# A change to a kernel

A Trainium2 kernel in raw Bass. Each change is traced through the code before it is run; then its result is given, and at the end why.

## The inputs

From the reference program:

~~~python
kernel_name = 'mk_decoder_postln_d1_seqx_r4_f1f54d'
~~~

The reference program's inputs, by name, type and shape:

~~~text
x: float32 [2, 512, 1024]
ctx_4096: float32 [2, 1024, 1024]
L0_attn_qkv_w: float32 [12288, 1024]
L0_attn_out_w: float32 [1024, 4096]
L0_attn_gate_w: float32 [4096, 1024]
L0_attn_norm_w: float32 [4096]
L0_xattn_x1_scale: float32 [1]
L0_xattn_x1_zp: float32 [1]
L0_xattn_x2_scale: float32 [1]
L0_xattn_x2_zp: float32 [1]
L0_ffn_up: float32 [16, 64, 256]
L0_ffn_down: float32 [16, 256, 64]
L0_ffn_perm: int32 [1024]
~~~

## The kernel

This version passes the check below. Parts that the changes do not touch are left out, as marked.

~~~python
# ... lines 1 to 6 stand in the diff
I32 = mybir.dt.int32
ALU = mybir.AluOpType
ACT = mybir.ActivationFunctionType
P = 128
B, S, D = 2, 512, 1024
KT = D // P
ST = S // P
H, HD = 32, 128
GH = 2
NG = H // GH
HT = S // 2
CTX = 1024
FH, FD, FM = 16, 64, 256
FP = FH * FD // P
HALF = 512
W_SCALE = 64.0
# ... lines 23 to 27 left out
LAYER_IDX, N_LAYERS = 1, 32
NSTAGE = 5
NH = 8
F_SCALE = 16.0
NX = 6
QT = KT // 2
# ... lines 34 to 36 left out
G_BLOCK = {0: 0, 2: 1, 3: 2, 1: 3}
# ... lines 38 to 47 left out
STAGGER = (1, 1)
# ... lines 49 to 57 stand in the diff
     "acc", "ctx_scaled", "ctx_clamped", "row_mm", "row", "norm_mm", "norm_var", "norm_eps", "norm_rstd",
     "resid", "stats", "aggr", "var_eps", "rstd", "shift", "normed", "q1_scaled", "q1_clamped", "q1_n", "q1_tmm",
# ... lines 60 to 67 stand in the diff
    + [f"gathered{b}_{p}" for b in range(B) for p in range(FP)]
)
HELD = ("held", 0)
# ... lines 71 to 77 stand in the diff
BESIDE_KV = {
    "p1": "a0 s2",
# ... lines 80 to 94 left out
        self.slots, self.free_at, self.at = list(slots), free_at, 0
    def take(self):
        assert any(self.free_at[slot] is not HELD for slot in self.slots)
        while self.free_at[self.slots[self.at]] is HELD:
            self.at = (self.at + 1) % len(self.slots)
        slot, self.at = self.slots[self.at], (self.at + 1) % len(self.slots)
        token, self.free_at[slot] = self.free_at[slot], HELD
        return slot, slot, token
    def give(self, slot, token):
        self.free_at[slot] = token
    def join(self, other):
        self.slots += other.slots
class Plan:
    def __init__(self):
        self.steps, self.value = [], {}
        self.bank_free = [None] * 8
        self.ring, self.main_ring, self.aring = (Ring(r, self.bank_free) for r in (range(3), range(3, 7), range(7, 8)))
# ... lines 112 to 122 left out
        self.sig_at, self.sig_free = 0, [None, None]
# ... lines 124 to 135 stand in the diff
        self.h_free, self.h_at = [None] * NH, 0
# ... lines 137 to 140 left out
    def tick(self, name, by=1):
        self.value[name] = self.value.get(name, 0) + by
        return name, self.value[name]
    def add(self, kind, **fields):
        fields["kind"] = kind
        self.steps.append(fields)
        return fields
    def load(self, b, s):
        i, slot, free = self.raw.take()
# ... lines 150 to 163 left out
        _, b, i = item["what"]
# ... lines 165 to 173 left out
        slot = self.loads % 2
# ... lines 175 to 177 left out
        self.unsplit.append(dict(what=what, slot=slot, landed=landed))
# ... lines 179 to 190 left out
        lo = self.tick("w_lo")
# ... lines 192 to 202 left out
        lo = self.tick("w_lo")
# ... lines 204 to 219 left out
        lo = self.tick("w_lo")
# ... lines 221 to 227 left out
        block, x, bank = PRODUCTS[i]
        free = {1: self.bank_free[0], 7: self.bank_free[2], 2: self.t_seeded, 6: self.t_seeded, 5: self.t_u3,
                4: self.t_u3, 3: self.t_c22}[i]
# ... lines 231 to 233 left out
        mm = self.t_mm[i] = self.tick("prod_mm")
# ... lines 235 to 252 left out
        place, sign = ((0, 1.0), (1, 1.0), (2, -1.0), (None, -1.0))[r]
# ... lines 254 to 259 left out
    def gate_out(self, r):
        done, place, sign = self.result(r)
# ... lines 262 to 264 left out
    def silu(self, done, place, sign, dst, dst_free):
        st = self.add("silu", done=done, place=place, sign=sign, silu=self.tick("silu"),
                      dst=dst, free=dst_free if isinstance(dst_free, list) else [dst_free], slot=self.late_slot,
                      hi=self.tick("qkv_hi"))
        return st["silu"], self.tick("qkv_lo")
    def qk_out(self, which, r):
# ... lines 271 to 302 stand in the diff
        self.release(place, lo)
        self.qk_done[("k", r // 2, b)] = lo
        self.add("v_turn_late", b=b, r=r, slot=self.late_slot, ready=lo, free=max(self.v_hl_free))
        turned = self.tick(f"v_late{b}", 32)
        if r == 1:
            self.v_done[b] = [[turned]] * GH
    def v_out(self, r):
        done, place, sign = self.result(r)
        silu, lo = self.silu(done, place, sign, ("v_unit", r), self.s_free if r == 2 else self.vo_free)
        self.release(place, lo)
        self.add("v_turn", r=r, ready=lo, free=max(self.v_hl_free))
        self.v_turned[r] = self.tick(f"v_turned{r}", 16)
        if r == 2:
# ... lines 316 to 322 stand in the diff
    def part_v(self, v, part):
# ... lines 324 to 326 left out
        before = (v["free"][0], v["free"][1], v.get("copied"), v.get("sub"))[part]
        mm = self.tick("v_mm")
# ... lines 329 to 340 left out
    def end_v(self, v, half):
# ... lines 342 to 348 stand in the diff
        self.part_v(v, 0)
# ... lines 350 to 354 left out
    def scores(self, n, unit, whole=False):
# ... lines 356 to 367 stand in the diff
    def attend(self, n, unit, whole=False):
        h, b = n * GH + unit // 2, unit % 2
        i, bank, free = self.aring.take()
        gi = self.sig_at % 2
        self.sig_at += 1
        st = self.add("attend", h=h, b=b, bank=bank, free=free, s=self.s_ready, v=self.v_done[b][h % GH], gi=gi,
                      mm=self.tick("attend_mm"), sq_free=self.sig_free[gi], sq=self.tick("sq"), ssq_before=self.ssq_done,
# ... lines 375 to 380 stand in the diff
            self.rate_free[h % GH] = st["inter"]
            self.q_read = st["mm"]
        self.s_free = st["mm"]
        self.v_hl_free[b] = st["mm"]
        self.ssq_done = self.sig_free[gi] = self.tick("ssq")
        self.attended = dict(bank=bank, i=i, sq=st["sq"])
# ... lines 387 to 390 left out
    def gated(self, n, unit):
        h, b, bank = n * GH + unit // 2, unit % 2, self.attended["bank"]
        blocked = n < N_BLOCKED
        self.add("gated", h=h, b=b, bank=bank, sq=self.attended["sq"], gate=self.gate_done[h % GH], unit=unit,
                 blocked=blocked, free=[self.scores_mm[1 if unit < 2 else 3]] if blocked else [])
        done = self.gate_free[h % GH] = self.g_unit[unit] = self.tick("gated")
        if not blocked:
            done = self.split_block(G_BLOCK[unit], ("bank", bank), done)
        self.aring.give(self.attended["i"], done)
# ... lines 400 to 402 left out
        after = {S3: [self.g_unit[0], self.g_unit[1], self.g_done.get(0)], S2: [self.g_unit.get(3), self.g_done.get(S3)],
                 S1: [self.g_unit.get(3), self.g_summed], S4: [self.g_done.get(1), self.g_summed]}[block]
# ... lines 405 to 407 left out
        self.split_block(block, ("unit", {S3: 0, S2: 0, S1: 1, S4: 2}[block]), self.g_sums[block])
# ... lines 409 to 414 stand in the diff
        before = {1: free[0], 7: free[2], 2: read.get("seed"), 6: read.get("seed"), 5: read.get("u2"), 4: read.get("p7"),
# ... lines 416 to 421 left out
        st = self.add("out_stage", n=n, s=s, stage=stage, products=products, banks=at["banks"], seed_free=free[1], adds=[])
        if stage == 0:
            read["seed"] = self.tick("out_seeded")
        def add(place, b, half, mm):
            key = (b, s, half)
            st["adds"].append(dict(place=place, b=b, half=half, mm=mm, before=self.acc_done.get(key)))
            self.acc_done[key] = self.tick("acc")
            return self.acc_done[key]
# ... lines 430 to 440 left out
    def out(self, n, b, s, half):
        i, bank, free = self.main_ring.take()
        st = self.add("out", n=n, b=b, s=s, half=half, bank=bank, free=free, w=self.vo_ready[1] if n < NG - 1 else self.late_ready,
                      gated=max(self.g_done[G_BLOCK[i * B + b]] for i in range(GH)), mm=self.tick("out_mm"),
                      before=self.acc_done.get((b, s, half)))
        self.acc_done[(b, s, half)] = self.tick("acc")
        self.main_ring.give(bank, self.acc_done[(b, s, half)])
        for i in range(GH):
            self.g_free[G_BLOCK[i * B + b]] = st["mm"]
        if n < NG - 1:
# ... lines 451 to 457 stand in the diff
            self.add("rate", h=n * GH + g, what=what, free=self.rate_free[g])
            self.rate_ready[g] = self.tick(f"rate_in{g}", 16)
# ... lines 460 to 463 left out
        st = self.add("context_row", b=b, ready=self.ctx_done[b], row_free=self.row_free[b], parts=[])
        for _ in range(2):
# ... lines 466 to 474 left out
        st = self.add("normalise", b=b, s=s, rstd=("rstd", self.steps_rstd(b, s)), shift=self.tick("shift"))
# ... lines 476 to 479 left out
        i, bank, free = self.ring.take()
        st = self.add("row_scale", b=b, s=s, bank=bank, free=free, ssq=self.ssq_done, mm=self.tick("norm_mm"),
                      var=self.tick("norm_var"))
# ... lines 483 to 486 left out
        st = self.add("residual", b=b, s=s, slot=j, rs=rs, landed=landed, acc=max(self.acc_done[(b, s, i)] for i in range(2)))
        done = self.tick("resid")
# ... lines 489 to 491 left out
        j, slot, free = self.raw.take()
        st = self.add("quantise", b=b, s=s, slot=slot, free=free, x=x1, scaled=self.tick("q1_scaled"),
                      clamped=self.tick("q1_clamped"), dst_free=self.q1n_free[(b, s % 2)])
# ... lines 495 to 497 left out
        i, bank, free = self.ring.take()
        st = self.add("q1_transpose", b=b, s=s, bank=bank, free=free, q1n=q1n, mm=self.tick("q1_tmm"),
                      dst_free=self.q1t_free[(b, s % 2)])
# ... lines 501 to 506 left out
        i, bank, free = self.ring.take()
        st = self.add("row_sum", b=b, s=s, bank=bank, free=free, q1t=q1t, ctx=self.ctx_done[b],
                      mm=self.tick("rsum_mm"), rsum=self.tick("rsum"), row=self.row_done[b])
        self.ring.give(i, st["rsum"])
        rowed = self.tick("rowed")
        st = self.add("ctx_product", b=b, s=s, rowed=rowed, parts=[])
        for _ in range(2):
# ... lines 514 to 521 left out
        j, slot, free = self.raw.take()
        st = self.add("x2_store", b=b, s=s, slot=slot, free=free, x2=x2, parts=[])
        for _ in range(2):
# ... lines 525 to 534 left out
        to_sum, to_add, begun, totals, done = [], [], [], [], []
# ... lines 536 to 622 left out
        st = self.add("last_stats", b=b, banks=[t[1] for t in totals], sum1=done[0], sum2=done[1], mean=self.tick("mean"),
                      spread=[self.tick("mean_spread") for _ in range(ST)], mean2=self.tick("mean2"),
                      var=self.tick("var"), var_c=self.tick("var_c"))
# ... lines 626 to 649 left out
def product_pair(plan, kind, n, slots, order=(1, 7, 2, 6, 5, 4, 3), b=None, put_off=()):
# ... lines 651 to 677 left out
def main_part(plan):
# ... lines 679 to 749 left out
    for n in range(1, NG):
        last, stashing = n == NG - 1, n <= B * KT // 2
        def score(i):
            return lambda: plan.scores(n - 1, UNITS[i])
        def attend(i):
            return lambda: plan.attend(n - 1, UNITS[i])
        def gated(i):
            return lambda: plan.gated(n - 1, UNITS[i])
        def stages(*steps):
            return [lambda step=step: plan.out_stage(n - 1, step // 4, step % 4) for step in steps]
        def out(*js):
            return [lambda j=j: plan.out(n - 1, j // 8, j // 2 % 4, j % 2) for j in js]
        def part(i):
            return lambda: split_pair(i)
        def gate(r):
# ... lines 765 to 771 stand in the diff
            return lambda: plan.turn_keys(g)
        def units(i):
            return [lambda: plan.split_unit(i)] if blocked else []
# ... lines 775 to 777 left out
            return [lambda: plan.split_sum(block)] if blocked else []
# ... lines 779 to 787 stand in the diff
        })
# ... lines 789 to 811 left out
        product_pair(plan, "k", n, {
            "p1": stages(4) + stages(5) + ([stash] if stashing else []),
# ... lines 814 to 822 stand in the diff
            "p1": stages(12) + [turn(1), part(1)],
            "p7": stages(13) + [part(2)],
# ... lines 825 to 833 left out
    plan.late_units_free = plan.pair_slot_free[late]
# ... lines 835 to 838 left out
    plan.first_mm = dict(plan.t_mm)
# ... lines 840 to 842 left out
    for slot in range(NSTAGE):
        plan.raw.free_at[slot] = plan.tmp_free if slot == 4 else plan.pair_slot_free[slot // 2]
# ... lines 845 to 847 left out
    plan.ring = plan.main_ring
# ... lines 849 to 868 left out
        free = [max(plan.v_hl_free), ("rowed", plan.value["rowed"])]
        plan.h_free[:] = [free] * 4 + [[plan.g_free[i]] for i in range(4)]
        plan.sum_free[1] = [plan.q1n_free[(0, 0)], plan.q1n_free[(0, 1)]]
# ... lines 872 to 875 left out
        plan.ring = plan.main_ring = Ring(range(7), plan.bank_free)
# ... lines 877 to 894 left out
    plan = Plan()
# ... lines 896 to 898 left out
class Chip:
    def __init__(self, nc, stack, dram):
        def sb(name, shape, dt):
            return stack.enter_context(nc.sbuf_tensor(name, shape, dt))
        self.dram = dram
        self.sem = {n: stack.enter_context(nc.semaphore(n)) for n in SEMAPHORES}
# ... lines 905 to 910 left out
        self.units = {name: sb(f"{name}_units", [P, GH, 2, B, S], F16) for name in ("q", "k")}
        self.gates = sb("gate_units", [P, GH, B, S], F32)
        self.sig32 = [sb(f"sig32_{i}", [P, S], F32) for i in range(2)]
        self.s7 = sb("p7_copy", [P, S], F32)
        self.s_kt = sb("scores_keys", [P, 7 * S], F16)
        self.v_hl = sb("v_split", [P, 2, 2, B, 2, GH, HD], F16)
        self.g = sb("gated_split", [P, 7, 2, S], F16)
        self.decay_sb = [sb(f"decay_sb{i}", [P, S], F32) for i in range(2)]
        self.ssq = sb("ssq", [P, B, S], F32)
        self.nw_sb = sb("norm_w_sb", [P, H], F32)
        self.ident32 = sb("ident32", [P, P], F32)
# ... lines 922 to 931 stand in the diff
        self.stats = late[:, 3 * P:3 * P + 12].rearrange("p (h k) -> p h k", h=2)
# ... lines 933 to 970 left out
        self.banks = [stack.enter_context(nc.psum_tensor(f"bank{i}", [P, HALF], F32)) for i in range(8)]
# ... lines 972 to 990 left out
        src = self.sums_pair[:, :] if part == 2 else self.raw_pair[:, slot, blocks]
# ... lines 992 to 998 left out
        src = self.sums_pair[:, :] if part == 2 else self.raw_pair[:, slot, blocks]
# ... lines 1000 to 1003 left out
        src = self.raw_pair[:, slot, 2 * part:2 * part + 2].rearrange("p c m -> p (c m)")
# ... lines 1005 to 1017 left out
        first, last = slice(0, QT), slice(QT, KT)
# ... lines 1019 to 1022 left out
    def placed(self, place):
        return self.s7[:, :] if place is None else self.banks[place][:, :]
    def split_targets(self, st):
        dst = st["dst"]
        if dst[0] == "kv":
            _, b, r = dst
# ... lines 1029 to 1032 left out
    def split_target(self, dst):
        if dst[0] == "v":
            return [self.v_hl[:, dst[2], n, dst[1]].rearrange("p i g d -> p (i g d)") for n in range(2)]
        if dst[0] == "v_unit":
            return [self.v_units[dst[1]][:, n * S:(n + 1) * S] for n in range(2)]
# ... lines 1038 to 1046 stand in the diff
        return self.small[:, st["b"] * ST + st["s"]]
# ... lines 1048 to 1054 stand in the diff
    if token is not None:
        engine.wait_ge(sem[token[0]], token[1])
def sync_program(sp, c, plan):
    sem = c.sem
    for st in plan.steps:
        kind = st["kind"]
        if kind == "load":
            until(sp, sem, st["free"])
            sp.dma_start(c.raw[st["slot"]][:, :], c.dram["x_n"][st["b"], st["s"]]).then_inc(sem[f"raw_in{st['slot']}"], 16)
        elif kind == "ffn_load":
            until(sp, sem, st["free"])
            sp.dma_start({"up": c.up_sb, "down": c.down_sb}[st["name"]], c.dram[st["name"]]).then_inc(sem["ffn_in"], 16)
        elif kind == "decay":
            slot = st["h"] % 2
            for token in st["free"]:
                until(sp, sem, token)
            sp.dma_start(c.decay_sb[slot][:, 0:st["width"]], c.dram["decay"][st["h"]][:, 0:st["width"]]
                         ).then_inc(sem[f"decay_in{slot}"], 16)
# ... lines 1073 to 1085 stand in the diff
            sp.dma_start(c.raw_pair[:, slot].rearrange("p (h c) m -> p h (c m)", h=GH),
                         c.pair_source(st["what"])).then_inc(sem[f"pair_in{slot}"], 16)
        elif kind == "v_turn":
            r = st["r"]
            sp.wait_ge(sem["qkv_lo"], st["ready"][1])
            until(sp, sem, st["free"])
            sp.dma_start(c.v_hl[:, r % 2, :, :, :, 1 - r // 2].rearrange("p n b i d -> p (n b i) d"),
                         c.v_units[r], transpose=True).then_inc(sem[f"v_turned{r}"], 16)
        elif kind == "v_turn_late":
            b, r = st["b"], st["r"]
            sp.wait_ge(sem["qkv_lo"], st["ready"][1])
            until(sp, sem, st["free"])
# ... lines 1098 to 1104 left out
                         c.stash_of(st["slot"])[1]).then_inc(sem["stash_out"], 16)
        elif kind == "ctx_load":
            b, i = st["b"], st["i"]
            until(sp, sem, st["free"])
# ... lines 1109 to 1116 left out
def three(pe, out, pairs, fresh=True):
    n = 3 * len(pairs)
    m = 0
    for (a_hi, a_lo), (b_hi, b_lo) in pairs:
        for a, b in ((a_hi, b_hi), (a_hi, b_lo), (a_lo, b_hi)):
            m += 1
            last = pe.matmul(out, a, b, start=fresh and m == 1, stop=m == n, skip_group_check=not fresh)
    return last
def tensor_program(pe, c, plan):
    sem = c.sem
    for st in plan.steps:
# ... lines 1128 to 1137 left out
            until(pe, sem, st["free"])
# ... lines 1139 to 1155 left out
            until(pe, sem, st["before"])
# ... lines 1157 to 1181 left out
        elif kind == "attend":
# ... lines 1183 to 1185 left out
            for token in st["v"]:
                until(pe, sem, token)
            whole, (_, s_hl, off) = st["whole"], c.scores_of(st)
# ... lines 1189 to 1201 stand in the diff
                pe.matmul(bank[:, to], vh, sl, start=False, stop=False)
# ... lines 1203 to 1217 stand in the diff
            until(pe, sem, st["free"])
            pe.wait_ge(sem["w_lo"], st["w"][1])
            pe.wait_ge(sem["g_lo"], st["gated"][1])
# ... lines 1221 to 1224 left out
        elif kind == "out_stage":
            cols = slice(st["s"] * P, (st["s"] + 1) * P)
            for p in st["products"]:
                block, w, place = OUT_PRODUCTS[p["i"]]
                out, fresh, last = c.banks[st["banks"][place]][:, :], p["i"] in (1, 7), p["i"] in (2, 3, 4)
                until(pe, sem, p["before"])
# ... lines 1231 to 1346 left out
def scalar_program(act, c, plan):
# ... lines 1348 to 1351 left out
    for st in plan.steps:
# ... lines 1353 to 1400 left out
        elif kind == "scores":
            groups, s_hl, off = c.scores_of(st)
            for group, part in zip(groups, st["parts"]):
                width, at = sum(width_of(j, st["whole"]) for j in group), off[group[0]]
                act.wait_ge(sem["decayed"], part["decayed"][1])
                until(act, sem, st["s_free"])
                act.activation(s_hl[:, 0, at:at + width], c.banks[part["bank"]][:, 0:width], ACT.Copy,
                               scale=1.0).then_inc(sem["s_hi"])
        elif kind == "attend":
# ... lines 1410 to 1412 left out
            if not st["whole"]:
                act.wait_ge(sem["joined"], st["joined"][1])
            act.activation(c.sig32[st["gi"]][:, :], bank[:, :], ACT.Square).then_inc(sem["sq"])
# ... lines 1416 to 1425 stand in the diff
            until(act, sem, st["free"])
            act.activation(c.g[:, st["block"], 0], c.g_source(st["src"]), ACT.Copy, scale=G_SCALE).then_inc(sem["g_hi"])
        elif kind == "out_stage":
            if st["stage"] == 0:
                act.wait_ge(sem["out_mm"], st["products"][0]["mm"][1])
                until(act, sem, st["seed_free"])
                act.activation(c.banks[st["banks"][1]][:, :], c.banks[st["banks"][0]][:, :], ACT.Copy).then_inc(sem["out_seeded"])
        elif kind == "wo_split":
            src, (hi, _) = c.wo_blocks(st["part"], st["slot"])
            for token in st["free"]:
                until(act, sem, token)
            act.wait_ge(sem[st["ready"][0]], st["ready"][1])
            act.activation(hi, src, ACT.Copy, scale=W_SCALE).then_inc(sem["w_hi"])
# ... lines 1439 to 1488 left out
def vector_program(dve, c, plan):
    sem = c.sem
    dve.memset(c.ssq[:, :, :], 0.0).then_inc(sem["ones_set"])
    def split_low(src, scale, hi, lo):
        return dve.scalar_tensor_tensor(out=lo, in0=src, scalar=scale, in1=hi, op0=ALU.mult, op1=ALU.subtract)
    for st in plan.steps:
# ... lines 1495 to 1568 left out
        elif kind == "quant_consts":
# ... lines 1570 to 1579 left out
            dve.tensor_tensor(c.kc, c.c1s, c.c2, ALU.mult).then_inc(sem["norm_eps"])
            dve.wait_ge(sem["norm_eps"], 3)
            dve.tensor_scalar(c.kc, c.kc, float(CTX), None, ALU.mult).then_inc(sem["quant_set"])
            dve.wait_ge(sem["quant_set"], 1)
        elif kind == "scores":
            slot = st["h"] % 2
            dve.wait_ge(sem[f"decay_in{slot}"], st["decay"][1])
            groups, s_hl, off = c.scores_of(st)
            for turn in range(len(groups) + 1):
                if turn < len(groups):
                    part, width = st["parts"][turn], 0
                    dve.wait_ge(sem["score_mm"], part["mm"][1])
                    if st["whole"]:
                        for j in groups[turn]:
                            n = S - P * j
                            ps = c.banks[part["bank"]][:, width:width + n]
                            ins = dve.tensor_tensor(ps, ps, c.decay_sb[slot][:, 0:n], ALU.mult)
# ... lines 1597 to 1604 stand in the diff
                    width, at = sum(width_of(j, st["whole"]) for j in group), off[group[0]]
                    dve.wait_ge(sem["s_hi"], part["hi"][1])
# ... lines 1607 to 1632 stand in the diff
        elif kind == "gated":
# ... lines 1634 to 1638 left out
            for token in st["free"]:
                until(dve, sem, token)
            dve.scalar_tensor_tensor(out=c.g32[st["unit"]] if st["blocked"] else bank[:, :], in0=bank[:, :],
                                     scalar=c.nw_sb[:, h:h + 1], in1=c.gate_at(st), op0=ALU.mult,
                                     op1=ALU.mult).then_inc(sem["gated"])
        elif kind == "g_split":
            hi, lo = (c.g[:, st["block"], i] for i in range(2))
            dve.wait_ge(sem["g_hi"], st["hi"][1])
            split_low(c.g_source(st["src"]), G_SCALE, hi, lo).then_inc(sem["g_lo"])
# ... lines 1648 to 1840 left out
def kernel(x, ctx_4096, L0_attn_qkv_w, L0_attn_out_w, L0_attn_gate_w, L0_attn_norm_w, L0_xattn_x1_scale,
# ... lines 1842 to 1845 left out
    def rows(a):
        return np.ascontiguousarray(a)
    x = np.asarray(x)
    xf = x.reshape(B * S, D)
    qkv = np.asarray(L0_attn_qkv_w).reshape(H, 3, HD, KT, P)
# ... lines 1851 to 1858 stand in the diff
        "w_qk": rows(qkv[:, 0:2].transpose(0, 1, 4, 3, 2).reshape(H, 2, P, KT * HD)),
        "w_v": rows(qkv[:, 2].reshape(NG, GH, HD, KT, P)[[0, NG - 1]].transpose(0, 4, 3, 1, 2).reshape(2, P, KT * GH * HD)),
        "w_vt": rows(qkv[:, 2].reshape(NG, GH, HD, KT, P)[:, ::-1].transpose(0, 1, 4, 3, 2).reshape(H, P, KT * HD)),
        "w_gate": rows(np.asarray(L0_attn_gate_w).reshape(H, HD, KT, P).transpose(0, 3, 2, 1).reshape(H, P, KT * HD)),
# ... lines 1863 to 1869 stand in the diff
            L0_xattn_x1_scale, L0_xattn_x1_zp, L0_xattn_x2_scale, L0_xattn_x2_zp)])[None, :], (P, 4))),
# ... lines 1871 to 1875 left out
    dram = {n: nc.dram_tensor(n, a.shape, mybir.dt.from_np(a.dtype), kind="ExternalInput").ap() for n, a in data.items()}
    dram["out"] = [nc.dram_tensor(f"out_t{b}", (D, S), F32, kind="ExternalOutput").ap() for b in range(B)]
    dram["ctx16"] = [nc.dram_tensor(f"ctx16_{b}", (P, KT * D), BF16, kind="Internal").ap() for b in range(B)]
    dram["scratch"] = [nc.dram_tensor(f"x2_t{b}", (D, S), F32, kind="Internal").ap() for b in range(B)]
# ... lines 1880 to 1882 left out
~~~

## The check

Each version is built for the chip and then run in the instruction-level simulator with its race detector on. The run must end, and the outputs must be finite and agree with the reference within bounds. A version can fail by a data race, a semaphore race, a deadlock, NaN or inf, wrong values, a read of memory that it has not written, or a refusal by the build. The simulator fills memory that was never written with NaN and refuses most reads of bytes that still belong to an earlier tile.

## Change 1, to the kernel above

~~~diff
--- before.py
+++ after.py
@@ -1,6 +1,7 @@
 import concourse.bass as bass
 from concourse import mybir
 from contextlib import ExitStack
+import math
 F32 = mybir.dt.float32
 F16 = mybir.dt.float16
 BF16 = mybir.dt.bfloat16
@@ -49,9 +50,11 @@
 SCORE_GROUPS = ((0,), (1, 3), (2,))
 S_OFF = {0: 0, 1: S, 3: 2 * S - P, 2: 2 * S}
 N_SCORES = sum(S - P * j for j in range(ST))
-HALF_GROUPS = ((0, 2), (1, 3))
-H_OFF = {0: 0, 2: HT, 1: 2 * HT, 3: 2 * HT + P}
-N_HALF = 2 * (HT + P)
+NC = ST
+CHUNK_GROUPS = ((0, 1, 2, 3),)
+C_OFF = {j: j * P for j in range(ST)}
+SLOPES = [(2.0 ** (-8.0 / H * (h + 1.0))) * (1.0 - LAYER_IDX / (N_LAYERS - 1 + 1e-5) + 1e-5) for h in range(H)]
+CARRY = [math.exp(-P * slope) for slope in SLOPES]
 SEMAPHORES = (
     ["const_in", "ones_set", "constants", "quant_set", "x_hi", "x_lo", "w_hi", "w_lo", "silu", "qkv_hi", "qkv_lo",
      "gate_sig", "score_mm", "decayed", "s_hi", "s_lo", "attend_mm", "sq", "gated", "g_sum", "g_hi", "g_lo", "ssq", "out_mm", "out_seeded",
@@ -60,8 +63,8 @@
      "q1_t", "rsum_mm", "rsum", "rowed", "x_mm", "x_acc", "t_mm", "t_copy", "ffn_in", "f_hi", "f_lo", "up_mm", "gelu", "down_mm", "y", "sum_act", "sum1", "sum2", "sq_last", "total_mm", "mean", "mean_spread", "mean_mm", "mean2", "var", "var_c",
      "rs", "rs_spread", "rs_mm", "y_sub", "y_mul", "stored", "bits_set", "x_t1", "x_t3", "x_t2", "x_t4", "pair_sum",
      "prod_mm", "seeded", "p7_copied", "u3", "c22", "v_mm", "v_copied", "v_sub",
-     "k_rate", "kd_hi", "kd_lo", "state_mm", "st_hi", "st_lo", "inter_mm", "inter", "joined"]
-    + [f"k_turned{h}" for h in range(GH)] + [f"rate_in{i}" for i in range(2)]
+     "k_rate", "kd_hi", "kd_lo", "state_mm", "carry", "carried", "st_hi", "st_lo", "inter_mm", "inter", "joined"]
+    + [f"k_turned{r}" for r in range(GH * 2)] + [f"rate_in{i}" for i in range(2)]
     + ["stashed", "stash_out"] + [f"ctx_in{b}" for b in range(B)] + [f"pair_in{i}" for i in range(2)] + [f"v_turned{r}" for r in range(GH * 2)] + [f"v_late{b}" for b in range(B)] + [f"xm_in{i}" for i in range(4)]
     + [f"raw_in{i}" for i in range(NSTAGE)] + [f"raw_out{i}" for i in range(NSTAGE)]
     + [f"decay_in{i}" for i in range(2)]
@@ -71,7 +74,7 @@
 FIRST = {
     "before": "x0 v0 t1 v1 l x2 p00 t3 p10 x1 p11 p01 x3 w0 t2 p02 w2 p12 x5 p03",
     "q": {"p1": "x4 x6 w1 e00", "p7": "l", "p6": "w0 w1 p13", "p5": "w2", "p4": "l", "p3": "w0"},
-    "k": {"p1": "e10", "p6": "w1 w2 l d0", "p5": "j0", "p3": "d1 c w0 j1"},
+    "k": {"p1": "e10", "p6": "w1 w2 l d0", "p5": "j0 d3", "p4": "j3 d2", "p3": "j2 d1 c w0 j1"},
     "gate": {"p2": "e01 e11", "p6": "s0", "p5": "g0", "p4": "w1 w2", "p3": "l g2 g3 g1"},
 }
 BEFORE_KV = "n8 n9 n11 n13 s0 n10"
@@ -124,12 +127,14 @@
         self.decay_ready, self.decay_free = {}, [None, None]
         self.v_done, self.v_hl_free, self.v_turned = [None, None], [None, None], [None] * GH * 2
         self.s_ready, self.s_free = None, None
-        self.q_read, self.kd, self.k_turned, self.st_done = None, {}, [None] * GH, [None] * GH
+        self.q_read, self.kd, self.k_turned, self.st_done = None, {}, [None] * GH * 2, [None] * GH
+        self.late_kd_free = None
         self.rate_ready, self.rate_free = [None, None], [None, None]
         self.g_done, self.g_free, self.g_split, self.scores_mm = {}, [None] * 7, None, {}
         self.g_unit, self.g_sums, self.g_summed = {}, {}, None
         self.ssq_done, self.acc_done = ("ones_set", 1), {}
         self.ctx_done, self.stash = [None, None], None
+        self.part_written = set()
         self.row_done, self.row_free = [None, None], [None, None]
         self.q1n_free, self.q1t_free = {}, {}
         self.x2_stored, self.x2_over = [[], []], [None, None]
@@ -271,32 +276,43 @@
         done, place, sign = self.result(r)
         silu, lo = self.silu(done, place, sign, (which, r), [self.qk_free, self.g_split] if which == "k" else
                              [self.qk_free, self.q_read])
-        if which == "k" and r % 2 == 0:
-            self.kd[r // 2] = place, silu
+        if which == "k":
+            self.kd[r] = place, silu
         else:
             self.release(place, lo)
         for b in range(B):
             self.qk_done[(which, r // 2, b)] = lo
-    def decay_keys(self, g):
-        place, silu = self.kd[g]
+    def decay_keys(self, r):
+        place, silu = self.kd[r]
         gi = self.sig_at % 2
         self.sig_at += 1
-        self.add("k_decay", g=g, gi=gi, place=place, silu=silu, sig_free=self.sig_free[gi], rate=self.rate_ready[g])
-        rate = self.rate_free[g] = self.sig_free[gi] = self.tick("k_rate")
+        self.add("k_decay", r=r, gi=gi, place=place, silu=silu, sig_free=self.sig_free[gi], rate=self.rate_ready[r // 2])
+        rate = self.rate_free[r // 2] = self.sig_free[gi] = self.tick("k_rate")
         self.release(place, rate)
-        self.kd[g] = gi, rate
-    def turn_keys(self, g):
-        gi, rate = self.kd[g]
-        self.add("k_turn", g=g, gi=gi, rate=rate, free=self.s_free, hi=self.tick("kd_hi"), before=self.q_read)
+        self.kd[r] = gi, rate
+    def turn_keys(self, r):
+        gi, rate = self.kd[r]
+        free = self.late_kd_free if r % 2 else self.s_free
+        self.add("k_turn", r=r, gi=gi, rate=rate, free=free, hi=self.tick("kd_hi"), before=self.q_read)
         lo = self.sig_free[gi] = self.tick("kd_lo")
         self.steps[-1]["lo"] = lo
-        self.s_free = self.k_turned[g] = self.tick(f"k_turned{g}", 16)
-    def state(self, g):
-        i, bank, free = self.main_ring.take()
-        self.add("state", g=g, bank=bank, free=free, turned=self.k_turned[g], v=self.v_first[g],
-                 mm=self.tick("state_mm"), hi=self.tick("st_hi"))
-        self.st_done[g] = self.tick("st_lo")
+        self.k_turned[r] = self.tick(f"k_turned{r}", 16)
+        if r % 2:
+            self.late_kd_free = self.k_turned[r]
+        else:
+            self.s_free = self.k_turned[r]
+    def state(self, n, g):
+        (i, bank, free), (i2, bank2, free2) = self.main_ring.take(), self.main_ring.take()
+        gi = self.sig_at % 2
+        self.sig_at += 1
+        self.add("state", h=n * GH + g, g=g, gi=gi, sig_free=self.sig_free[gi], carry=self.tick("carry"), bank=bank, free=free, bank2=bank2, free2=free2,
+                 turned=self.k_turned[2 * g:2 * g + 2], v=self.v_first[g], v2=self.v_second[g], mm=self.tick("state_mm"),
+                 mm2=self.tick("state_mm"), second=self.tick("carried"), third=self.tick("carried"), hi=self.tick("st_hi"))
+        self.st_done[g] = self.sig_free[gi] = self.tick("st_lo")
         self.main_ring.give(i, self.st_done[g])
+        self.main_ring.give(i2, self.st_done[g])
+        self.part_written.discard(bank)
+        self.part_written.add(bank2)
     def kv_out(self, b, r):
         done, place, sign = self.result(r)
         silu, lo = self.silu(done, place, sign, ("kv", b, r), [self.qk_free, self.g_split, self.late_units_free])
@@ -316,7 +332,8 @@
             self.s_free = self.v_turned[r]
         if r == 1:
             self.v_done = [[self.v_turned[2:], self.v_turned[:2]] for _ in range(B)]
-            self.v_first = [[self.v_turned[2]], [self.v_turned[0]]]
+            self.v_first = [self.v_turned[2], self.v_turned[0]]
+            self.v_second = [self.v_turned[3], self.v_turned[1]]
     def begin_v(self, b):
         (_, bank0, free0), (_, bank1, free1) = self.main_ring.take(), self.main_ring.take()
         return dict(b=b, banks=(bank0, bank1), free=(free0, free1), mm=[None, None])
@@ -342,7 +359,7 @@
         bank = v["banks"][half]
         silu, done = self.silu(v["mm"][half], bank, 1.0, ("v", v["b"], half), self.v_hl_free[v["b"]])
         self.v_done[v["b"]] = [[done]] * GH
-        self.v_first = [[done]] * GH
+        self.v_first = self.v_second = [done] * GH
         self.main_ring.give(bank, done)
     def values(self, b):
         v = self.begin_v(b)
@@ -356,12 +373,13 @@
         h, b = n * GH + unit // 2, unit % 2
         st = self.add("scores", h=h, b=b, qk=max(self.qk_done[(name, unit // 2, b)] for name in ("q", "k")),
                       s_free=self.s_free, decay=self.decay_ready[h % 2], parts=[], whole=whole)
-        for _ in (SCORE_GROUPS if whole else HALF_GROUPS):
+        for _ in (SCORE_GROUPS if whole else CHUNK_GROUPS):
             i, bank, free = self.main_ring.take()
             part = dict(bank=bank, free=free, mm=self.tick("score_mm"), decayed=self.tick("decayed"),
                         hi=self.tick("s_hi"))
             self.s_ready = self.tick("s_lo")
             self.main_ring.give(bank, self.s_ready)
+            self.part_written.discard(bank)
             st["parts"].append(part)
         self.qk_free = self.scores_mm[unit] = part["mm"]
         self.decay_free[h % 2] = part["decayed"]
@@ -375,6 +393,7 @@
                       whole=whole)
         if not whole:
             j, st["bank2"], st["free2"] = self.main_ring.take()
+            self.part_written.add(st["bank2"])
             st["state"], st["rate"] = self.st_done[h % GH], self.rate_ready[h % GH]
             st["inter_mm"], st["inter"], st["joined"] = self.tick("inter_mm"), self.tick("inter"), self.tick("joined")
             self.main_ring.give(j, st["inter"])
@@ -409,6 +428,9 @@
     def out_stage(self, n, s, stage):
         if stage == 0:
             taken = [self.main_ring.take() for _ in range(3)]
+            whole = next(j for j, t in enumerate(taken) if t[1] not in self.part_written)
+            taken[1], taken[whole] = taken[whole], taken[1]
+            self.part_written -= {t[1] for t in taken}
             self.out_at = dict(ring=[t[0] for t in taken], banks=[t[1] for t in taken], free=[t[2] for t in taken], read={})
         at = self.out_at
         free, read = at["free"], at["read"]
@@ -451,7 +473,7 @@
             self.vo_free = st["mm"]
     def load_decay(self, h, whole=False):
         slot = h % 2
-        self.add("decay", h=h, free=[self.decay_free[slot]] + ([self.rate_free[slot]] if whole else []), width=S if whole else HT)
+        self.add("decay", h=h, free=[self.decay_free[slot]] + ([self.rate_free[slot], self.q_read] if whole else []), width=S if whole else P)
         self.decay_ready[slot] = self.tick(f"decay_in{slot}", 16)
     def load_rates(self, n, what):
         for g in range(GH):
@@ -765,7 +787,7 @@
             return lambda: plan.gate_out(r)
         blocked = n <= N_BLOCKED
         def state(g):
-            return lambda: plan.state(g)
+            return lambda: plan.state(n - 1, g)
         def decay(g):
             return lambda: plan.decay_keys(g)
         def turn(g):
@@ -779,9 +801,10 @@
         def wo(part):
             return lambda: split_vo(part)
         product_pair(plan, "gate", n, {
-            "p1": [state(0), part(0), part(1)] + [part(2), wo_sum],
-            "p7": [attend(0), score(1), gated(0)],
-            "p6": units(0) + [attend(1), gated(1), score(2), state(1)],
+            "p1": [part(0), part(1)] + [part(2), wo_sum],
+            "p7": [state(0)],
+            "p2": [attend(0), score(1), gated(0)],
+            "p6": units(0) + [state(1), attend(1), gated(1), score(2)],
             "p5": [wo(0)],
             "p4": sums(S3) + [gate(0), attend(2), score(3), gated(2)] + split_sum(S3) + [wo(1)],
             "p3": [gate(1), wo(2)] + units(2),
@@ -814,9 +837,9 @@
             "p7": stages(6),
             "p2": stages(7),
             "p6": [part(0)] + stages(8) + [decay(0), part(1)] + stages(9),
-            "p5": stages(10) + [part(2)] + [turn(0)],
-            "p4": [decay(1)] + stages(11),
-            "p3": [part(0)],
+            "p5": stages(10) + [part(2)] + [turn(0), decay(3)],
+            "p4": [turn(3), decay(2)] + stages(11),
+            "p3": [part(0), turn(2), decay(1)],
         })
         plan.load_rates(n, "q")
         product_pair(plan, "v", n, {
@@ -922,10 +945,12 @@
         self.perm_sb = sb("perm_sb", [P, KT], I32)
         self.quant_sb = sb("quant_sb", [P, 4], F32)
         self.qc = sb("quant_consts", [P, 8], F32)
-        self.s_half = self.s_kt[:, 0:2 * N_HALF].rearrange("p (n s) -> p n s", n=2)
+        self.s_chunk = self.s_kt[:, 0:2 * S].rearrange("p (n s) -> p n s", n=2)
         self.s_hl = self.s_kt[:, 0:2 * N_SCORES].rearrange("p (n s) -> p n s", n=2)
         self.kd = self.s_kt[:, 0:2 * S]
         self.k_t = self.s_kt[:, 3 * S:7 * S].rearrange("p (h n b i d) -> p h n b i d", h=GH, n=2, b=B, i=2)
+        self.kd_late = self.s_kt[:, 2 * S:3 * S]
+        self.k_t3 = [self.decay_sb[g][:, HT:S].bitcast(F16).rearrange("p (n b d) -> p n b d", n=2, b=B) for g in range(GH)]
         late = self.s_kt[:, 5 * S:7 * S].bitcast(F32)
         self.ones32, self.neg_half = late[:, 0:P], late[:, P:P + ST]
         self.small = late[:, 2 * P:2 * P + 8 * B * ST].rearrange("p (t k) -> p t k", k=8)
@@ -1038,9 +1063,11 @@
         name, r = dst
         return [self.units[name][:, r // 2, n, :, r % 2 * HT:(r % 2 + 1) * HT] for n in range(2)]
     def rate(self, g, n):
-        return self.decay_sb[g][:, HT:S].unsqueeze(1).to_broadcast([P, n, HT])
+        return self.decay_sb[g][:, P:2 * P].unsqueeze(1).to_broadcast([P, n, P])
+    def keys_of(self, g, c):
+        return self.k_t[:, g, :, :, c] if c < 2 else self.k_t3[g]
     def scores_of(self, st):
-        return (SCORE_GROUPS, self.s_hl, S_OFF) if st["whole"] else (HALF_GROUPS, self.s_half, H_OFF)
+        return (SCORE_GROUPS, self.s_hl, S_OFF) if st["whole"] else (CHUNK_GROUPS, self.s_chunk, C_OFF)
     def gate_at(self, st):
         return self.gates[:, st["h"] % GH, st["b"]]
     def small_of(self, st):
@@ -1048,7 +1075,7 @@
     def stats_of(self, st):
         return self.stats
 def width_of(j, whole):
-    return S - P * j if whole else HT - P * (j % 2)
+    return S - P * j if whole else P
 def like(ap, dst):
     return ap if len(dst.shape) == 2 else ap.rearrange("p (b s) -> p b s", b=B)
 def until(engine, sem, token):
@@ -1073,13 +1100,17 @@
         elif kind == "rate":
             slot = st["h"] % 2
             until(sp, sem, st["free"])
-            sp.dma_start(c.decay_sb[slot][:, HT:S], c.dram["rates"][("k", "q").index(st["what"]), st["h"]]
+            sp.dma_start(c.decay_sb[slot][:, P:2 * P], c.dram["rates"][("k", "q").index(st["what"]), st["h"]]
                          ).then_inc(sem[f"rate_in{slot}"], 16)
         elif kind == "k_turn":
             sp.wait_ge(sem["kd_lo"], st["lo"][1])
             until(sp, sem, st["before"])
-            sp.dma_start(c.k_t[:, st["g"]].rearrange("p n b i d -> p (n b i) d"), c.kd,
-                         transpose=True).then_inc(sem[f"k_turned{st['g']}"], 16)
+            if st["r"] % 2 == 0:
+                sp.dma_start(c.k_t[:, st["r"] // 2].rearrange("p n b i d -> p (n b i) d"), c.kd,
+                             transpose=True).then_inc(sem[f"k_turned{st['r']}"], 16)
+            else:
+                sp.dma_start(c.k_t3[st["r"] // 2].rearrange("p n b d -> p (n b) d"), c.kd_late,
+                             transpose=True).then_inc(sem[f"k_turned{st['r']}"], 16)
         elif kind == "pair_load":
             slot = st["slot"]
             until(sp, sem, st["free"])
@@ -1189,13 +1220,17 @@
             if not whole:
                 until(pe, sem, st["free2"])
                 pe.wait_ge(sem["st_lo"], st["state"][1])
-                state = [c.k_t[:, st["h"] % GH, n, b, 0] for n in range(2)]
-                q = c.units["q"][:, st["h"] % GH, :, b, HT:S]
-                three(pe, c.banks[st["bank2"]][:, 0:HT], [(state, (q[:, 0], q[:, 1]))]).then_inc(sem["inter_mm"])
+                q = c.units["q"][:, st["h"] % GH, :, b]
+                for k in range(1, NC):
+                    state = c.keys_of(st["h"] % GH, k - 1)
+                    at = slice((k - 1) * P, k * P)
+                    mm = three(pe, c.banks[st["bank2"]][:, at], [((state[:, 0, b], state[:, 1, b]),
+                                                                  (q[:, 0, k * P:(k + 1) * P], q[:, 1, k * P:(k + 1) * P]))], k == 1)
+                mm.then_inc(sem["inter_mm"])
             for j in range(ST):
                 n = width_of(j, whole)
                 at, to = slice(off[j], off[j] + n), slice(j * P, j * P + n)
-                first, last = (j == 0, j == ST - 1) if whole else (j % 2 == 0, j % 2 == 1)
+                first, last = (j == 0, j == ST - 1) if whole else (True, True)
                 vh, vl = (c.v_hl[:, j // 2, n_, b, j % 2, st["h"] % GH] for n_ in range(2))
                 sh, sl = s_hl[:, 0, at], s_hl[:, 1, at]
                 pe.matmul(bank[:, to], vh, sh, start=first, stop=False)
@@ -1203,15 +1238,23 @@
                 mm = pe.matmul(bank[:, to], vl, sh, start=False, stop=last)
             mm.then_inc(sem["attend_mm"])
         elif kind == "state":
-            g, bank = st["g"], c.banks[st["bank"]]
+            g = st["g"]
+            def chunk(out, k, b, fresh):
+                return three(pe, out, [([c.keys_of(g, k)[:, n, b] for n in range(2)],
+                                        [c.v_hl[:, k // 2, n, b, k % 2, g] for n in range(2)])], fresh)
             until(pe, sem, st["free"])
-            until(pe, sem, st["turned"])
-            for token in st["v"]:
-                until(pe, sem, token)
+            until(pe, sem, st["turned"][0])
+            until(pe, sem, st["v"])
+            for k in range(2):
+                for b in range(B):
+                    at = (k * B + b) * HD
+                    mm = chunk(c.banks[st["bank"]][:, at:at + HD], k, b, at == 0)
+            mm.then_inc(sem["state_mm"])
+            until(pe, sem, st["free2"])
+            until(pe, sem, st["turned"][1])
+            until(pe, sem, st["v2"])
             for b in range(B):
-                mm = three(pe, bank[:, b * HD:(b + 1) * HD],
-                           [([c.k_t[:, g, n, b, i] for n in range(2)], [c.v_hl[:, 0, n, b, i, g] for n in range(2)])
-                            for i in range(2)])
+                mm = chunk(c.banks[st["bank2"]][:, b * HD:(b + 1) * HD], 2, b, b == 0)
             mm.then_inc(sem["state_mm"])
         elif kind == "out":
             cols = slice(st["s"] * P, (st["s"] + 1) * P)
@@ -1416,10 +1459,18 @@
         elif kind == "k_turn":
             act.wait_ge(sem["k_rate"], st["rate"][1])
             until(act, sem, st["free"])
-            act.activation(c.kd[:, 0:S], c.sig32[st["gi"]][:, :], ACT.Copy).then_inc(sem["kd_hi"])
+            n, dst = (HT, c.kd_late) if st["r"] % 2 else (S, c.kd)
+            act.activation(dst[:, 0:n], c.sig32[st["gi"]][:, 0:n], ACT.Copy).then_inc(sem["kd_hi"])
         elif kind == "state":
+            first, sig = c.banks[st["bank"]][:, 0:HT], c.sig32[st["gi"]]
             act.wait_ge(sem["state_mm"], st["mm"][1])
-            act.activation(c.k_t[:, st["g"], 0, :, 0], c.banks[st["bank"]][:, 0:B * HD].rearrange("p (b d) -> p b d", b=B),
+            act.activation(c.k_t[:, st["g"], 0, :, 0], first.rearrange("p (b d) -> p b d", b=B), ACT.Copy)
+            until(act, sem, st["sig_free"])
+            act.activation(sig[:, 0:HT], first, ACT.Copy, scale=CARRY[st["h"]]).then_inc(sem["carry"])
+            act.wait_ge(sem["carried"], st["second"][1])
+            act.activation(c.k_t[:, st["g"], 0, :, 1], sig[:, HT:S].rearrange("p (b d) -> p b d", b=B), ACT.Copy)
+            act.wait_ge(sem["carried"], st["third"][1])
+            act.activation(c.k_t3[st["g"]][:, 0], c.banks[st["bank2"]][:, 0:HT].rearrange("p (b d) -> p b d", b=B),
                            ACT.Copy).then_inc(sem["st_hi"])
         elif kind == "g_split":
             act.wait_ge(sem[st["ready"][0]], st["ready"][1])
@@ -1597,8 +1648,8 @@
                             width += n
                     else:
                         n = width_of(groups[turn][0], False)
-                        ps = c.banks[part["bank"]][:, 0:2 * n].rearrange("p (c s) -> p c s", c=2)
-                        ins = dve.tensor_tensor(ps, ps, c.decay_sb[slot][:, 0:n].unsqueeze(1).to_broadcast([P, 2, n]), ALU.mult)
+                        ps = c.banks[part["bank"]][:, 0:ST * n].rearrange("p (c s) -> p c s", c=ST)
+                        ins = dve.tensor_tensor(ps, ps, c.decay_sb[slot][:, 0:n].unsqueeze(1).to_broadcast([P, ST, n]), ALU.mult)
                     ins.then_inc(sem["decayed"])
                 if turn > 0:
                     group, part = groups[turn - 1], st["parts"][turn - 1]
@@ -1607,26 +1658,45 @@
                     split_low(c.banks[part["bank"]][:, 0:width], 1.0, s_hl[:, 0, at:at + width],
                               s_hl[:, 1, at:at + width]).then_inc(sem["s_lo"])
         elif kind == "k_decay":
-            k, src = (t.rearrange("p (b s) -> p b s", b=B) for t in (c.sig32[st["gi"]][:, :], c.placed(st["place"])))
+            out, src, g = c.sig32[st["gi"]][:, :], c.placed(st["place"]), st["r"] // 2
+            if st["r"] % 2:
+                out = out[:, 0:HT].rearrange("p (b s) -> p b s", b=B)
+                src = src.rearrange("p (b s) -> p b s", b=B)[:, :, 0:P]
+                rate = c.rate(g, B)
+            else:
+                out, src = (t.rearrange("p (c s) -> p c s", c=2 * B) for t in (out, src))
+                rate = c.rate(g, 2 * B)
             dve.wait_ge(sem["silu"], st["silu"][1])
             until(dve, sem, st["sig_free"])
             until(dve, sem, st["rate"])
-            dve.tensor_tensor(k, src, c.rate(st["g"], B), ALU.mult).then_inc(sem["k_rate"])
+            dve.tensor_tensor(out, src, rate, ALU.mult).then_inc(sem["k_rate"])
         elif kind == "k_turn":
             dve.wait_ge(sem["kd_hi"], st["hi"][1])
-            split_low(c.sig32[st["gi"]][:, :], 1.0, c.kd[:, 0:S], c.kd[:, S:2 * S]).then_inc(sem["kd_lo"])
+            n, dst = (HT, c.kd_late) if st["r"] % 2 else (S, c.kd)
+            split_low(c.sig32[st["gi"]][:, 0:n], 1.0, dst[:, 0:n], dst[:, n:2 * n]).then_inc(sem["kd_lo"])
         elif kind == "state":
-            hi, lo = (c.k_t[:, st["g"], n, :, 0] for n in range(2))
+            bank, sig, third = c.banks[st["bank"]], c.sig32[st["gi"]], c.banks[st["bank2"]][:, 0:HT]
+            dve.wait_ge(sem["carry"], st["carry"][1])
+            dve.tensor_tensor(sig[:, HT:S], sig[:, 0:HT], bank[:, HT:S], ALU.add).then_inc(sem["carried"])
+            dve.wait_ge(sem["state_mm"], st["mm2"][1])
+            dve.wait_ge(sem["carried"], st["second"][1])
+            dve.scalar_tensor_tensor(out=third, in0=sig[:, HT:S], scalar=CARRY[st["h"]], in1=third, op0=ALU.mult,
+                                     op1=ALU.add).then_inc(sem["carried"])
             dve.wait_ge(sem["st_hi"], st["hi"][1])
-            split_low(c.banks[st["bank"]][:, 0:B * HD].rearrange("p (b d) -> p b d", b=B), 1.0, hi, lo).then_inc(sem["st_lo"])
+            for k, src in enumerate((bank[:, 0:HT], sig[:, HT:S])):
+                hi, lo = (c.k_t[:, st["g"], n, :, k] for n in range(2))
+                split_low(src.rearrange("p (b d) -> p b d", b=B), 1.0, hi, lo)
+            hi, lo = (c.k_t3[st["g"]][:, n] for n in range(2))
+            split_low(third.rearrange("p (b d) -> p b d", b=B), 1.0, hi, lo).then_inc(sem["st_lo"])
         elif kind == "attend":
             if not st["whole"]:
-                tmp, bank = c.sig32[st["gi"]][:, 0:HT], c.banks[st["bank"]][:, HT:S]
+                tmp, bank = c.sig32[st["gi"]][:, 0:S - P], c.banks[st["bank"]][:, P:S]
                 dve.wait_ge(sem["inter_mm"], st["inter_mm"][1])
                 until(dve, sem, st["sq_free"])
                 until(dve, sem, st["rate"])
-                dve.tensor_tensor(tmp, c.banks[st["bank2"]][:, 0:HT], c.decay_sb[st["h"] % GH][:, HT:S],
-                                  ALU.mult).then_inc(sem["inter"])
+                dve.tensor_tensor(tmp.rearrange("p (c s) -> p c s", c=NC - 1),
+                                  c.banks[st["bank2"]][:, 0:S - P].rearrange("p (c s) -> p c s", c=NC - 1),
+                                  c.rate(st["h"] % GH, NC - 1), ALU.mult).then_inc(sem["inter"])
                 dve.wait_ge(sem["attend_mm"], st["mm"][1])
                 dve.wait_ge(sem["inter"], st["inter"][1])
                 dve.tensor_tensor(bank, bank, tmp, ALU.add).then_inc(sem["joined"])
@@ -1851,8 +1921,8 @@
     slope = (2.0 ** (-8.0 / H * (np.arange(H) + 1.0))) * (1.0 - LAYER_IDX / (N_LAYERS - 1 + 1e-5) + 1e-5)
     dist = np.arange(S)[None, :] - np.arange(P)[:, None]
     decay = np.where(dist >= 0, np.exp(-slope[:, None, None] * np.maximum(dist, 0)), 0.0).astype(np.float32)
-    step = np.arange(HT)
-    rates = np.exp(-slope[None, :, None] * np.stack([HT - 1 - step, step + 1])[:, None, :]).astype(np.float32)
+    step = np.arange(P)
+    rates = np.exp(-slope[None, :, None] * np.stack([P - 1 - step, step + 1])[:, None, :]).astype(np.float32)
     data = {
         "x_t": rows(xf.T.reshape(KT, P, B, 2, HT).transpose(1, 0, 3, 2, 4).reshape(P, KT, B * S)),
         "x_n": rows(xf.reshape(B, ST, P, D)),
@@ -1863,7 +1933,7 @@
         "w_out": rows(np.asarray(L0_attn_out_w).T.reshape(H, HD, D)),
         "norm_w": rows(np.asarray(L0_attn_norm_w).reshape(H, HD).T),
         "decay": decay,
-        "rates": rows(np.broadcast_to(rates[:, :, None, :], (2, H, P, HT))),
+        "rates": rows(np.broadcast_to(rates[:, :, None, :], (2, H, P, P))),
         "ident": np.eye(P, dtype=np.float32),
         "ctx_in": rows(np.asarray(ctx_4096).reshape(B, KT, P, D)),
         "quant": rows(np.broadcast_to(np.concatenate([np.asarray(a).reshape(1) for a in (
~~~

### Trace

1. Hunks in order.
   - `math`, `CHUNK_GROUPS`, `C_OFF` and `CARRY` are new; score groups become one bank of four 128-column blocks.
   - Semaphores `carry`, `carried` and `k_turned0..3`.
   - The k slots get d3/j3/d2/j2.
   - Plan: `kd` is kept per r, `late_kd_free`, `part_written`, a two-bank `state`, and `v_first`/`v_second`.
   - `out_stage` swaps banks; decay width is P; whole decay also waits on `q_read`.
   - Chip: `s_chunk` (0:2S), `kd_late` (2S:3S), `k_t3` (`decay_sb` HT:S as F16), `rate` in P:2P.
   - SP, PE, ACT and DVE branches follow these; `rates` in DRAM shrinks to P columns.

2. Arithmetic. With decay e^-slope, the state after chunk k is CARRY·S(k-1) plus the sum of key·value·exp(-slope(127-s)). A query at step s of chunk k needs exp(-slope(s+1))·S(k-1). `rates` holds `P - 1 - step` and `step + 1`, and CARRY is exp(-128·slope). For head 0 slope is about 0.814, so CARRY is about 6e-46, effectively zero and finite. The DVE adds `sig[:, 0:HT]` (already scaled) to `bank[:, HT:S]`, then computes third = second·CARRY + chunk 2. `plan.state(n - 1, g)` gives the head attended in that pass. The recurrence is right.

3. Shapes. `k_t3`: 256 fp32 columns are 512 fp16, which is 2·2·128. `kd_late` has 512 columns, hi 0:256 and lo 256:512, matching (n b) d after the transpose. For even r, 512 columns split as (b, i, 128). For odd r only `0:P` of each batch half is taken, which is chunk 2; chunk 3 feeds no later chunk. The rate load [P,P] matches DRAM `(2, H, P, P)`. The transpose is 2-byte, SBUF destination, from SP only, 128 partitions, offset 1024 B: legal by the Trainium skill's DMA page.

4. Do columns of `decay_sb` clash? Decay uses 0:128, rate 128:256, `k_t3` 256:512. The whole decay load writes 0:512 and waits on `decay_free`, `rate_free` and `q_read`. Each non-whole attend sets `rate_free` and `q_read` together, and on PE the inter matmuls precede `attend_mm`. So when `rate_free` covers the last reader of that slot, `q_read` covers the `k_t3` reads as well. Next-group key turns into `k_t3` wait `until(sp, sem, st["before"])`, the same token.

5. Keys 0 and 1 are overwritten by states while PE still needs them? ACT writes `k_t[:, g, 0, :, 0]` after `st["mm"]`, which follows all four (k, b) products of chunks 0 and 1. Chunk 2 lives in `k_t3`, overwritten only after `carried` third, and that DVE step waits on `mm2`. Low halves are written after `st_hi`. PE in `attend` waits on `st_lo`, incremented by the last of three DVE writes. ACT and DVE are strict FIFO, so the trailing increments cover the earlier writes.

6. Same-engine reads. DVE reads `sig[:, HT:S]` after `dve.wait_ge(sem["carried"], st["second"][1])`. The low split of `third` follows `st_hi`, which ACT raises after waiting for `carried` third. ACT's second Copy reads PSUM, not an earlier ACT result. ACT leaves `bank` before `carry` rises, so the DVE read of that bank meets no ACT access; PE's chunk 2 goes to `bank2`.

7. Values. `v_turn` writes half `r % 2` of head `1 - r // 2`: head 0 is r=2 then r=3, head 1 is r=0 then r=1. `v_first = [v_turned[2], v_turned[0]]` and `v_second = [v_turned[3], v_turned[1]]` match; the PE now waits on a bare token, not a list. In `end_v`, `[done] * GH` also gives bare tokens, and the latest `qkv_lo` covers both halves.

8. sig32 slots. Order d0, j0, d3, j3, d2, j2, d1, j1 alternates a, b, a, b; `sig_free[a]` before d2 is turn 0's `kd_lo`. `state` waits `sig_free` on ACT before writing, and DVE's half follows `carry`; it then returns the slot at `st_lo`. The following attend waits on `sq_free`. Closed.

9. Do kd and `kd_late` get overwritten during a transpose? Turn 2 waits on `s_free = k_turned[0]`; turn 1 waits on `late_kd_free = k_turned[3]`. Scores chunks use 0:1024, equal to kd, under `s_free`. Whole scores reach 2·1280 = 2560 and so cover `kd_late`; the first one's `s_free` is an attend that stands on PE behind both heads' states, which waited on the `turned` tokens. The placement of `v_units[2]` is left out: if it reached into 2S:3S, `s_free` would not cover turn 1. The printed lines do not show that.

10. Are results ready at the new slots? Each r's place is now held until `decay_keys` releases it. Product 5 waits on `t_u3`, product 3 on `t_c22`, and the old loop used r=2 at p4. So d3 after p5, d2 at p4 and d1 at p3 fit the result order; `gate(1)` at p3 supports r=1. The body of `product_pair` is left out. The release token `k_rate` comes after the DVE low split of the same place in FIFO order.

11. PSUM bits. `three(..., at == 0)` starts only the first of four regions; later regions find clear bits, overwrite, then accumulate, as the Trainium skill's PSUM page states. Inter regions 0:384 do the same with `k == 1`. In `attend`, each 128-column block starts itself; clearing the other blocks' bits is harmless since they are finished.

12. Seeding. ACT copies p1 into `banks[1]`, then start=False matmuls add to it, so that bank's bits must be set on all columns. Inter leaves 384 columns set, state `bank2` 256. The swap picks a bank outside `part_written`. Could all three be in the set, raising StopIteration? From ring position b0: state0 b0,b1; attend0 b2; score1 b3; state1 b0,b1; attend1 b2; score2 b3; attend2 b0; score3 b1; attend3 b2. The set is then {b0, b2}, and any three of four banks include a full one. Whether score matmuls mark the whole bank rests on left-out start flags; the `discard` asserts it.

13. Deadlock? Every token added is made by an earlier step, or within `state` along PE, ACT, DVE, ACT, DVE with PE's second batch depending only on earlier tokens. SP's `k_turn` waits on `kd_lo`, with no added later dependence.

14. Remaining reads. The DVE tmp covers 0:384, `bank[:, P:S]` is 384, rate broadcasts 3·128. The DRAM decay slice `0:P` serves diagonal blocks. `s_chunk` holds 512 columns with `C_OFF` j·128. No unwritten column is read, and no DVE instruction takes two PSUM inputs: the in-place decay form's second input is SBUF, and the carry step reads `sig` and `third`.

15. Weighing. No printed line yields a fault. The riskiest new access is `k_t3` inside `decay_sb`, closed by `before=self.q_read` on the turn and by `self.q_read` in the whole decay load. Residual doubt lies in the place of `v_units[2]`, the score start flags and `product_pair`. The forecast is that the check is met.

Verdict before the run: it passes the check (chance of passing: 77 in 100).

### Result

The version passed the check. It also gave the right result on a Trainium2 chip.

## Why change 1 passed

A near version failed with a data race:

~~~text
PsumBankConflict: PSUM bank conflict (core 0): DVE READ(bank4) and the earlier Activation READ(bank4) both use PSUM bank 4, partitions 0-31, and nothing orders them: the earlier instruction is Activation instruction #73 and engine DVE is only synchronized with Activation instructions through #72.
Prior Instruction I-14528 : ACT Activation out=[dt.float16@scores_keys_set+1536:[[3584, 128], [256, 2], [1, 128]]] in=[dt.float32@bank4_set:[[512, 128], [1, 256]], 0, 1, 0] func=ActivationFunctionType.Copy 
[cut]
~~~

From that version to this one:

~~~diff
--- before.py
+++ after.py
@@ -135,4 +135,5 @@
         self.ssq_done, self.acc_done = ("ones_set", 1), {}
         self.ctx_done, self.stash = [None, None], None
+        self.part_written = set()
         self.row_done, self.row_free = [None, None], [None, None]
         self.q1n_free, self.q1t_free = {}, {}
@@ -311,4 +312,6 @@
         self.main_ring.give(i, self.st_done[g])
         self.main_ring.give(i2, self.st_done[g])
+        self.part_written.discard(bank)
+        self.part_written.add(bank2)
     def kv_out(self, b, r):
         done, place, sign = self.result(r)
@@ -377,4 +380,5 @@
             self.s_ready = self.tick("s_lo")
             self.main_ring.give(bank, self.s_ready)
+            self.part_written.discard(bank)
             st["parts"].append(part)
         self.qk_free = self.scores_mm[unit] = part["mm"]
@@ -390,4 +394,5 @@
         if not whole:
             j, st["bank2"], st["free2"] = self.main_ring.take()
+            self.part_written.add(st["bank2"])
             st["state"], st["rate"] = self.st_done[h % GH], self.rate_ready[h % GH]
             st["inter_mm"], st["inter"], st["joined"] = self.tick("inter_mm"), self.tick("inter"), self.tick("joined")
@@ -424,4 +429,7 @@
         if stage == 0:
             taken = [self.main_ring.take() for _ in range(3)]
+            whole = next(j for j, t in enumerate(taken) if t[1] not in self.part_written)
+            taken[1], taken[whole] = taken[whole], taken[1]
+            self.part_written -= {t[1] for t in taken}
             self.out_at = dict(ring=[t[0] for t in taken], banks=[t[1] for t in taken], free=[t[2] for t in taken], read={})
         at = self.out_at
@@ -1457,7 +1465,7 @@
             first, sig = c.banks[st["bank"]][:, 0:HT], c.sig32[st["gi"]]
             act.wait_ge(sem["state_mm"], st["mm"][1])
+            act.activation(c.k_t[:, st["g"], 0, :, 0], first.rearrange("p (b d) -> p b d", b=B), ACT.Copy)
             until(act, sem, st["sig_free"])
             act.activation(sig[:, 0:HT], first, ACT.Copy, scale=CARRY[st["h"]]).then_inc(sem["carry"])
-            act.activation(c.k_t[:, st["g"], 0, :, 0], first.rearrange("p (b d) -> p b d", b=B), ACT.Copy)
             act.wait_ge(sem["carried"], st["second"][1])
             act.activation(c.k_t[:, st["g"], 0, :, 1], sig[:, HT:S].rearrange("p (b d) -> p b d", b=B), ACT.Copy)
~~~

The change breaks most easily in the ACT `state` branch. There ACT and DVE both read `bank`: ACT reads columns 0:HT for two Copies, and DVE reads `bank[:, HT:S]` right after `dve.wait_ge(sem["carry"], ...)`. Disjoint columns do not help. The Trainium skill's PSUM page says VectorE and ScalarE must not access one bank and quadrant at once, reads against reads included. That rule, which the message applies too, decides the case.

Here the Copy into `c.k_t[:, st["g"], 0, :, 0]` stands before the Copy that carries `.then_inc(sem["carry"])`. ACT is FIFO, so both reads are done when DVE is released.

The near version had that `k_t` Copy after the increment. The message's earlier ACT instruction, I-14528, writes `scores_keys` from column 1536 = 3·S, where `k_t` starts, and reads 256 columns of bank4. It is ACT #73, while DVE is synchronized only through #72, likely the Copy that raises `carry`. The DVE instruction is cut from the message; it is likely the add reading `bank[:, HT:S]`.

The `part_written` hunks guard the seed bank in `out_stage`. What their absence alone would give was not run.

The trace in hindsight. The forecast was right. Step 6 decided it: "ACT leaves `bank` before `carry` rises" is the order that the near version lacked. Step 15 ranked `k_t3` in `decay_sb` as the riskiest access, yet the near version's run failed at the order step 6 closes.

Recounted: 2·1280 = 2560 columns of whole scores, and {b0, b2} left in `part_written`.

Step 9 (place of `v_units[2]`), step 10 (`product_pair`) and step 12 (score start flags, place of attend 3) rested on left-out lines. The pass settles these doubts for this version as run, in the simulator and by the chip's right result; it does not show the unseen lines.

To carry over. When one engine's increment releases another engine onto the same PSUM bank, check that every read of that bank by the first engine stands at or before the instruction carrying the increment, or behind a wait that covers the other engine's access, even when both sides only read disjoint columns.
